# A change to a kernel

A Trainium2 kernel in raw Bass. Each change is traced through the code before it is run; then its result is given, and at the end why.

## The inputs

From the reference program:

~~~python
kernel_name = 'mk_conv_attn_hybrid_d2_conv_nhwc256_r4_6891e7'
~~~

The reference program's inputs, by name, type and shape:

~~~text
x: float32 [32, 16, 16, 64]
L0_conv_w_q: float32 [1, 1, 64, 256]
L0_conv_w_k: float32 [1, 1, 64, 256]
L0_conv_w_v: float32 [1, 1, 64, 256]
L0_conv_w_local: float32 [3, 3, 256, 256]
L0_conv_b_local: float32 [256]
L0_conv_w_out: float32 [1, 1, 256, 64]
L0_conv_b_out: float32 [64]
L1_attn_gamma: float32 [64]
L1_attn_beta: float32 [64]
L1_attn_Wq: float32 [64, 256]
L1_attn_Wk: float32 [64, 256]
L1_attn_Wv: float32 [64, 256]
L1_attn_Wg: float32 [64, 256]
L1_attn_bg: float32 [256]
L1_attn_Wo: float32 [256, 64]
L1_attn_bo: float32 [64]
L1_ffn_router_w: float32 [8, 64]
L1_ffn_w1: float32 [8, 682, 64]
L1_ffn_w2: float32 [8, 64, 682]
L1_ffn_w3: float32 [8, 682, 64]
~~~

## The kernel

This version passes the check below. Parts that the changes do not touch are left out, as marked.

~~~python
from contextlib import ExitStack
import concourse.bass as bass
from concourse import mybir
F32 = mybir.dt.float32
F32R = mybir.dt.float32r
ALU = mybir.AluOpType
ACT = mybir.ActivationFunctionType
AX = mybir.AxisListType
P = 128
BATCH, SIDE, C = 32, 16, 64
L = SIDE * SIDE
TOK = BATCH * L
# ... lines 13 to 19 left out
class Steps:
    def __init__(self, engine, sem, per=0):
        self.engine, self.sem, self.per = engine, sem, per
        self.base, self.n = 0, 0
    def round(self, i):
        assert self.per == 0 or self.n in (0, self.per), (self.n, self.per)
        self.base, self.n = i * self.per, 0
# ... lines 27 to 29 left out
    def settle(self):
        self.engine.wait_ge(self.sem, self.base + self.n)
    def then(self, ins):
        self.did(ins)
        self.settle()
class Shared:
    pass
def allocate(nc, ctx):
    def sb(name, shape, dt=F32):
        return ctx.enter_context(nc.sbuf_tensor(name, shape, dt))
    s = Shared()
    s.ident = sb("ident", [P, P])
    s.x1 = sb("residual", [P, TILES, C])
    s.mean_of_group = sb("mean_of_group", [P, P])
    s.fold = sb("fold", [P, C])
    return s
def constants(nc, s, sem):
    done, filled = sem("constants_done"), sem("constants_filled")
    with nc.Block() as block:
        @block.gpsimd
        def _(eng):
            eng.memset(s.ident[:, :], 0.0).then_inc(filled, 1)
            eng.wait_ge(filled, 1)
            eng.affine_select(out=s.ident[:, :], in_=s.ident[:, :], compare_op=ALU.not_equal, fill=1.0,
                              base=0, pattern=[[-1, P]], channel_multiplier=1).then_inc(done, 1)
            eng.memset(s.mean_of_group[:, :], 1.0 / (2 * L)).then_inc(done, 1)
            eng.memset(s.fold[:, :], 0.0).then_inc(filled, 1)
            for half in range(2):
                eng.wait_ge(filled, 2 + half)
                eng.affine_select(out=s.fold[:, :], in_=s.fold[:, :], compare_op=ALU.not_equal, fill=1.0,
                                  base=-half * C, pattern=[[-1, C]], channel_multiplier=1).then_inc(filled, 1)
            eng.wait_ge(filled, 4)
            eng.wait_ge(done, 2)
def conv_weights(nc, ctx, s, a, sem):
    def sb(name, shape, dt=F32):
        return ctx.enter_context(nc.sbuf_tensor(name, shape, dt))
    s.score_w = sb("score_w", [P, 2, 2, C])
    s.value_w = sb("value_w", [P, 2, 2, 2, C])
    s.tap_w = sb("tap_w", [P, TAPS, 2, C], F32R)
    s.conv_bias = sb("conv_bias", [P, 1])
    with ExitStack() as own:
        def tmp(name, shape, dt=F32):
            return own.enter_context(nc.sbuf_tensor(name, shape, dt))
# ... lines 73 to 88 left out
        with nc.Block() as block:
# ... lines 90 to 157 left out
            def _(eng):
# ... lines 159 to 164 left out
                eng.tensor_tensor(s.conv_bias[0:C, :], psB[0:C, 1, 256:257], b_out[:, :], ALU.add).then_inc(dve_did, 1)
# ... lines 166 to 169 left out
def group_norm(nc, s, sem):
    with ExitStack() as own:
        def tmp(name, shape, dt=F32):
            return own.enter_context(nc.sbuf_tensor(name, shape, dt))
# ... lines 174 to 187 left out
        def spread(t):
            return t[:, :, :].unsqueeze(3).to_broadcast([P, BATCH, groups, 2])
        with nc.Block() as block:
            @block.tensor
            def _(eng):
                eng.wait_ge(x_in, 16 * 2 * WIN)
                for k, t in enumerate((x, sq)):
                    for q in range(PARTS):
                        if k == 1:
                            eng.wait_ge(squares, 1)
                        for h in range(2):
                            first = 2 * q * per + h
                            last = eng.matmul(ps[:, k, q, :], s.mean_of_group[:, :], t[:, first:2 * (q + 1) * per:2, :],
# ... lines 201 to 209 left out
            def _(eng):
                mine = Steps(eng, dve_did)
                for q in range(PARTS):
                    eng.wait_ge(sums, q + 1)
                    mine.did(eng.tensor_reduce(mean[:, q * per:(q + 1) * per, :],
                                               ps[:, 0, q, :].rearrange("p (b g e) -> p b g e", g=groups, e=2), AX.X, ALU.add))
# ... lines 216 to 219 left out
                for q in range(PARTS):
                    eng.wait_ge(sums, PARTS + q + 1)
                    mine.did(eng.tensor_reduce(var[:, q * per:(q + 1) * per, :],
                                               ps[:, 1, q, :].rearrange("p (b g e) -> p b g e", g=groups, e=2), AX.X, ALU.add))
                mine.settle()
                eng.tensor_scalar(var[:, :, :], var[:, :, :], 1e-5, None, ALU.add).then_inc(var_ready, 1)
# ... lines 226 to 228 left out
                for h in range(2):
                    eng.tensor_tensor(half(s.xn, h), half(x, h), spread(rstd), ALU.mult).then_inc(normed, 1)
def newton(eng, mine, y, v, t):
    mine.then(eng.tensor_tensor(t, y, y, ALU.mult))
    mine.then(eng.tensor_tensor(t, t, v, ALU.mult))
    mine.then(eng.tensor_scalar(t, t, -0.5, 1.5, ALU.mult, ALU.add))
    mine.then(eng.tensor_tensor(y, y, t, ALU.mult))
def conv_attention(nc, s, a, sem):
    with ExitStack() as own:
        def tmp(name, shape, dt=F32):
            return own.enter_context(nc.sbuf_tensor(name, shape, dt))
# ... lines 240 to 273 left out
        def there(n):
            return sym(n) or 0 <= n < BATCH
        def rows(half):
            return slice(half * C, (half + 1) * C)
        with nc.Block() as block:
            @block.sync
            def _(eng):
# ... lines 281 to 283 left out
                def stage(n, par):
                    wait(eng, turned_n, n - 1)
                    eng.dma_start(staged[par][:, :, :], s.xn[:, bass.ds(2 * n, 2), :]).then_inc(staged_n[par], 16)
# ... lines 287 to 293 left out
            def _(eng):
# ... lines 295 to 302 left out
                def padded(n, par):
                    eng.wait_ge(xw_n, n + 1)
                    wait(eng, conv_n, n - 1)
                    for t in range(2):
                        eng.tensor_tensor(interior(par, t), squares(par, t),
                                          one[:, 0:1].unsqueeze(2).unsqueeze(3).to_broadcast([P, WIN, 2, WIN]), ALU.mult).then_inc(hi_n, 1)
# ... lines 309 to 312 left out
                def normalize(n, e):
# ... lines 314 to 316 left out
                    eng.tensor_tensor(probs[e][:, :, :], shifted[e][:, :, :],
                                      rden[e][:, :].unsqueeze(2).to_broadcast([P, HEADS, WTOK]), ALU.mult).then_inc(prob_n, 1)
# ... lines 319 to 410 left out
            def _(eng):
# ... lines 412 to 431 left out
                def evict(n):
                    eng.wait_ge(o_n, n + 1)
                    eng.activation(s.conv[:, bass.ds(n * L, L)], ps_c[:, 0:L], ACT.Identity, bias=s.conv_bias[:, 0:1]).then_inc(evict_n, 1)
# ... lines 435 to 454 left out
            def _(eng):
# ... lines 456 to 465 left out
                def maximum(n, e):
                    eng.wait_ge(s_n, n + 1)
                    eng.tensor_reduce(mx[e][:, :], scores(e), AX.X, ALU.max).then_inc(max_n, 1)
                def shift(n, e):
                    eng.wait_ge(max_n, 2 * n + e + 1)
                    wait(eng, prob_n, 2 * n + e - 1)
                    eng.tensor_tensor(shifted[e][:, :, :], scores(e),
                                      mx[e][:, :].unsqueeze(2).to_broadcast([P, HEADS, WTOK]), ALU.subtract).then_inc(sub_n, 1)
                def sums(n, e):
                    eng.wait_ge(exp_n, 2 * n + e + 1)
                    eng.tensor_reduce(den[e][:, :], shifted[e][:, :, :], AX.X, ALU.add).then_inc(den_n, 1)
# ... lines 477 to 495 left out
def axial_weights(nc, s, a, sem):
    with ExitStack() as own:
        def tmp(name, shape, dt=F32):
            return own.enter_context(nc.sbuf_tensor(name, shape, dt))
        raw = tmp("proj_raw", [P, 4, HC])
        loads, kept, scaled, split_n = sem("proj_loads"), sem("kept_loads"), sem("proj_scaled"), sem("proj_split")
        with nc.Block() as block:
# ... lines 503 to 520 left out
            def _(eng):
                eng.wait_ge(loads, 16 * 8)
                eng.tensor_scalar(raw[:, 0, :], raw[:, 0, :], D ** -0.5 * L ** -0.5, None, ALU.mult).then_inc(scaled, 1)
# ... lines 524 to 532 left out
def sym(n):
    return not isinstance(n, int)
def wait(eng, semaphore, n):
    if sym(n) or n > 0:
        eng.wait_ge(semaphore, n)
# ... lines 538 to 543 left out
def ln_center(eng, mine, b, center_n):
    mine.then(eng.tensor_reduce(b.sum[:, :], b.x[:, :, :], AX.X, ALU.add))
    mine.then(eng.tensor_scalar(b.sum[:, :], b.sum[:, :], 1.0 / C, None, ALU.mult))
    eng.tensor_tensor(b.xc[:, :, :], b.x[:, :, :], b.sum[:, :].unsqueeze(2).to_broadcast([P, PAIR, C]), ALU.subtract).then_inc(center_n, 1)
def ln_variance(eng, mine, b, sq_n, sq_wait, var_n):
    eng.wait_ge(sq_n, sq_wait)
    mine.then(eng.tensor_reduce(b.var[:, :], b.sq[:, :, :], AX.X, ALU.add))
    eps = 1e-5
    eng.tensor_scalar(b.var[:, :], b.var[:, :], (1 + eps) / C, eps * eps, ALU.mult, ALU.add).then_inc(var_n, 1)
def ln_scale(eng, mine, b, roots_n, root_wait, center_n):
# ... lines 554 to 557 left out
    mine.then(eng.tensor_tensor(b.xc[:, :, :], b.xc[:, :, :], b.rstd[:, :].unsqueeze(2).to_broadcast([P, PAIR, C]), ALU.mult))
# ... lines 559 to 566 left out
def axial_scores(nc, s, sem):
    with ExitStack() as own:
        def tmp(name, shape, dt=F32):
            return own.enter_context(nc.sbuf_tensor(name, shape, dt))
# ... lines 571 to 598 left out
        with nc.Block() as block:
            @block.gpsimd
            def _(eng):
# ... lines 602 to 605 left out
                def keep(m):
                    eng.wait_ge(res_n, m + 1)
                    eng.tensor_copy(s.x1[:, bass.ds(m * PAIR, PAIR), :], b.x[:, :, :]).then_inc(kept_n, 1)
                def body(m, par, half, norms, projects):
                    if norms:
                        wait(eng, f_n, m - 1)
                        eng.tensor_copy(staged[par][:, :, :], by_position[:, bass.ds(4 * PAIR * m, 4 * PAIR), :]).then_inc(staged_n, 1)
                    if projects:
                        keep(m - 1)
# ... lines 615 to 631 left out
            def _(eng):
# ... lines 633 to 648 left out
                def project(g):
# ... lines 650 to 652 left out
                    for m in range(4):
                        for k in range(2):
                            last = eng.matmul(ps_qk[m][:, :], s.proj[k][:, m // 2, (m % 2) * P:(m % 2 + 1) * P],
                                              s.xt[:, bass.ds(g * GTOK, GTOK)], start=(k == 0), stop=(k == 1))
# ... lines 657 to 665 left out
                def body(m, par, half, norms, projects):
# ... lines 667 to 671 left out
                    if sym(m) or m >= 3:
# ... lines 673 to 684 left out
            def _(eng):
# ... lines 686 to 691 left out
                def body(m, par, half, norms, projects):
                    if projects:
                        for j in range(2):
                            eng.wait_ge(x_n, 2 * m - 1 + j)
                            eng.activation(s.xt[:, bass.ds((2 * m - 2 + j) * GTOK, GTOK)], ps_x[j][:, :], ACT.Copy).then_inc(xt_n, 1)
# ... lines 697 to 714 left out
            def _(eng):
# ... lines 716 to 721 left out
                def body(m, par, half, norms, projects):
# ... lines 723 to 725 left out
                    if norms:
# ... lines 727 to 729 left out
                        eng.tensor_tensor(b.x[:, :, :], s.x1[:, bass.ds(m * PAIR, PAIR), :],
                                          ps_f[:, :].rearrange("p (t c) -> p t c", t=PAIR), ALU.add).then_inc(res_n, 1)
# ... lines 732 to 742 left out
                    if norms:
                        mine.then(eng.tensor_tensor(b.xc[:, :, :], b.xc[:, :, :], s.gamma[:, :].unsqueeze(1).to_broadcast(wide), ALU.mult))
                        eng.tensor_tensor(b.xc[:, :, :], b.xc[:, :, :], s.beta[:, :].unsqueeze(1).to_broadcast(wide), ALU.add).then_inc(z_n, 1)
# ... lines 746 to 757 left out
                mine.then(eng.tensor_reduce(top[:, :], att[:, :, :], AX.X, ALU.max))
                eng.tensor_tensor(att[:, :, :], att[:, :, :], top[:, :].unsqueeze(2).to_broadcast([P, 2, BATCH]), ALU.subtract).then_inc(top_n, 1)
                eng.wait_ge(exp_n, 1)
                mine.then(eng.tensor_reduce(den[:, :], att[:, :, :], AX.X, ALU.add))
                mine.then(eng.reciprocal(top[:, :], den[:, :]))
                mine.then(eng.tensor_tensor(att[:, :, :], att[:, :, :], top[:, :].unsqueeze(2).to_broadcast([P, 2, BATCH]), ALU.mult))
# ... lines 764 to 769 left out
def axial_values(nc, s, sem):
    with ExitStack() as own:
        def tmp(name, shape, dt=F32):
            return own.enter_context(nc.sbuf_tensor(name, shape, dt))
# ... lines 774 to 792 left out
        with nc.Block() as block:
            @block.gpsimd
            def _(eng):
                def body(g, par):
                    wait(eng, g_n, 2 * (g - par))
                    eng.tensor_copy(xs[par][:, :], s.xt[:, bass.ds(g * GTOK, GTOK)].bitcast(F32)).then_inc(xs_n, 1)
                by_groups(eng, body)
            @block.tensor
            def _(eng):
# ... lines 802 to 840 left out
                def body(m, par, this, before):
                    if this:
                        values(m, par)
                    if before:
# ... lines 845 to 848 left out
                    if before:
# ... lines 850 to 852 left out
            def _(eng):
                def body(g, par, this, before):
# ... lines 855 to 867 left out
            def _(eng):
                def body(g, par, this, before):
# ... lines 870 to 875 left out
                    if before:
                        for m in range(2):
                            eng.wait_ge(t_n, 2 * g + m - 1)
                            eng.wait_ge(g_c, 2 * g + m - 1)
                            eng.tensor_tensor(og[1 - par][:, m, :], ps_t[m][:, :], gate[1 - par][:, m, :], ALU.mult).then_inc(og_n, 1)
                        eng.wait_ge(r_n, g)
                        wait(eng, res_n, g - 1)
                        eng.tensor_tensor(biased[:, :, :], ps_r[:, 0:GROUP * C].rearrange("p (t c) -> p t c", c=C),
                                          s.bo[:, :].unsqueeze(1).to_broadcast([P, GROUP, C]), ALU.add).then_inc(biased_n, 1)
                        eng.wait_ge(biased_n, g)
                        tiles = s.x1[:, bass.ds((g - 1) * GROUP, GROUP), :]
                        eng.tensor_tensor(tiles, tiles, biased[:, :, :], ALU.add).then_inc(res_n, 1)
                rounds(eng, body)
EXPERTS, HID = 8, 682
HCHUNK, HCHUNKS = 114, 6
HPAD = HCHUNK * HCHUNKS
PAIRS_OF_CHUNKS = HCHUNKS // 2
SLOT = 512
FTILES = 2 * TOK // SLOT + EXPERTS - 1
SLOTS = FTILES * SLOT
EXPERT_ROWS = TOK // SLOT
R = SLOT // P
ROW = C + 2
def expert_weights(nc, s, a, sem):
    with ExitStack() as own:
        def tmp(name, shape, dt=F32):
            return own.enter_context(nc.sbuf_tensor(name, shape, dt))
        w13 = [tmp(f"w13_in{i}", [HCHUNK, HCHUNKS, 2, C]) for i in range(2)]
# ... lines 904 to 909 left out
        HALF = HCHUNKS // 2
        with nc.Block() as block:
            @block.gpsimd
            def _(eng):
                for i in range(2):
                    eng.memset(w13[i][:, HCHUNKS - 1], 0.0).then_inc(zeroed, 1)
                    eng.memset(w2[i][:, HID:HPAD], 0.0).then_inc(zeroed, 1)
                for t in range(TILES):
                    for k in range(2):
                        eng.indirect_dma_start(s.slot_x[:, :], bass.IndirectOffsetOnAxis(s.slot[k][:, t:t + 1], 0),
# ... lines 920 to 922 left out
            def _(eng):
                eng.wait_ge(zeroed, 4)
                whole = (HCHUNKS - 1) * HCHUNK
                for e in range(EXPERTS):
# ... lines 927 to 929 left out
                    for m, name in enumerate(("w1", "w3")):
                        w = a[f"L1_ffn_{name}"][e]
                        eng.dma_start(w13[i][:, 0:HCHUNKS - 1, m, :], w[0:whole, :].rearrange("(k p) c -> p k c", p=HCHUNK)).then_inc(in_n[i], 16)
                        eng.dma_start(w13[i][0:HID - whole, HCHUNKS - 1, m, :], w[whole:HID, :]).then_inc(in_n[i], 16)
                    eng.dma_start(w2[i][:, 0:HID], a["L1_ffn_w2"][e]).then_inc(in_n[i], 16)
            @block.tensor
            def _(eng):
                for e in range(EXPERTS):
# ... lines 938 to 948 left out
                    for k in range(HCHUNKS):
# ... lines 950 to 952 left out
            def _(eng):
                for e in range(EXPERTS):
# ... lines 955 to 958 left out
                    eng.activation(s.w2[:, e, :, :], ps_2[i][0:HCHUNK, 0:HCHUNKS * C].rearrange("p (k c) -> p k c", c=C),
                                   ACT.Copy).then_inc(w2_n, 1)
            @block.vector
            def _(eng):
                for e in range(EXPERTS):
                    eng.wait_ge(turned, 3 * e + 2)
                    eng.tensor_copy(s.w13[:, e, HALF * HCHUNK:HPAD], ps[1][e % 2][:, 0:HALF * HCHUNK]).then_inc(second_n, 1)
def route(nc, s, a, sem):
    with ExitStack() as own:
        def tmp(name, shape, dt=F32):
            return own.enter_context(nc.sbuf_tensor(name, shape, dt))
        mean, var, rstd, root = (tmp(f"rt_{n}", [P, TILES]) for n in ("mean", "var", "rstd", "root_of_var"))
        sq = [tmp(f"rt_sq{i}", [P, QTILES, C]) for i in range(2)]
        hl = [tmp(f"rt_hl{i}", [P, QTILES, P]) for i in range(2)]
        xt = [tmp(f"rt_xt{i}", [P, GTOK]) for i in range(2)]
        probs, work = tmp("rt_probs", [P, TILES, EXPERTS]), tmp("rt_work", [P, TILES, EXPERTS])
        pick = [tmp(f"rt_pick{k}", [P, TILES, EXPERTS]) for k in range(2)]
        number = tmp("rt_number", [P, EXPERTS])
        best = [tmp(f"rt_best{k}", [P, TILES]) for k in range(2)]
        small = tmp("rt_small", [P, TILES])
        before, ones = tmp("rt_before", [P, P]), tmp("rt_ones", [P, P])
        total, ahead = tmp("rt_total", [P, EXPERTS, TILES]), tmp("rt_ahead", [P, EXPERTS, TILES])
        one_row = tmp("rt_one_row", [P, TILES])
        step = tmp("rt_step", [P, EXPERT_ROWS])
        over = tmp("rt_over", [P, EXPERTS, EXPERT_ROWS])
        count, end, start = tmp("rt_count", [P, EXPERTS]), tmp("rt_end", [P, EXPERTS]), tmp("rt_start", [P, EXPERTS])
        slot_f = tmp("rt_slot_f", [P, TILES])
# ... lines 986 to 991 stand in the diff
        center_n, sq_n, var_n, root_n, z_n, hi_n, lo_n, x_n, xt_n, l_n, twin_n = (
            sem(f"rt_{n}") for n in ("center", "sq", "var", "root", "z", "hi", "lo", "x", "xt", "logit", "second_rows"))
        const_n, max_n, exp_n, picked_n, ranked_n, slots_n, zero_n = (
            sem(f"rt_{n}") for n in ("const", "max", "exp", "picked", "ranked", "slots", "zero_slots"))
        rw_n = sem("rt_router_loads")
        filled_n, ids_n = sem("rt_filled"), sem("rt_ids")
        blank = tmp("rt_blank", [P, R, ROW])
        def quarter(q):
            return slice(q * QTILES, (q + 1) * QTILES)
        with nc.Block() as block:
            @block.sync
            def _(eng):
                for half in range(2):
                    eng.dma_start(s.router[half * C:(half + 1) * C, :], a["L1_ffn_router_w"].rearrange("e c -> c e"),
                                  allow_slow_non_contiguous=True).then_inc(rw_n, 16)
                eng.wait_ge(filled_n, 2)
                eng.dma_start(s.slot_x[:, :].rearrange("(k p r) c -> p k (r c)", p=P, r=R),
                              blank[:, :, :].rearrange("p r c -> p (r c)").unsqueeze(1).to_broadcast([P, FTILES, R * ROW])).then_inc(zero_n, 16)
# ... lines 1010 to 1012 left out
                eng.dma_start(s.summed[TOK:TOK + SLOT, :].rearrange("(p r) c -> p r c", p=P), blank[:, :, 0:C]).then_inc(zero_n, 16)
                eng.wait_ge(zero_n, 16 * 6)
            @block.gpsimd
            def _(eng):
                eng.memset(blank[:, :, :], 0.0).then_inc(filled_n, 1)
                eng.wait_ge(filled_n, 1)
                for q in range(4):
                    wait(eng, ids_n, q)
                    eng.iota(s.rows[0][q * BATCH:(q + 1) * BATCH, :, C + 1].bitcast(mybir.dt.int32), pattern=[[4, TILES]], base=q,
                             channel_multiplier=L).then_inc(ids_n, 1)
                eng.wait_ge(ids_n, 4)
                eng.tensor_copy(s.rows[1][:, :, C + 1].bitcast(mybir.dt.int32), s.rows[0][:, :, C + 1].bitcast(mybir.dt.int32)).then_inc(ids_n, 1)
                eng.wait_ge(filled_n, 1)
                eng.iota(blank[:, :, C + 1].bitcast(mybir.dt.int32), pattern=[[1, R]], base=TOK, channel_multiplier=R).then_inc(filled_n, 1)
                eng.memset(ones[:, :], 1.0).then_inc(const_n, 1)
                eng.memset(one_row[:, :], 1.0).then_inc(const_n, 1)
                eng.wait_ge(const_n, 2)
                eng.affine_select(out=before[:, :], in_=ones[:, :], compare_op=ALU.is_gt, fill=0.0, base=0,
                                  pattern=[[1, P]], channel_multiplier=-1).then_inc(const_n, 1)
                for t, n, by in ((number, EXPERTS, 1), (step, EXPERT_ROWS, SLOT), (tile_no, FTILES, 1)):
                    eng.iota(t[:, :], pattern=[[by, n]], base=0, channel_multiplier=0,
                             allow_small_or_imprecise_dtypes=True).then_inc(const_n, 1)
                eng.wait_ge(ids_n, 5)
            @block.tensor
            def _(eng):
                eng.wait_ge(rw_n, 32)
                def logits(g):
                    eng.wait_ge(xt_n, g + 1)
                    for t in range(GROUP):
                        tile = g * GROUP + t
                        last = eng.matmul(ps_l[:, tile * EXPERTS:(tile + 1) * EXPERTS], xt[g % 2][:, t * P:(t + 1) * P], s.router[:, :],
                                          start=True, stop=True)
                    last.then_inc(l_n, 1)
                for g in range(GROUPS):
                    q, place = divmod(g, QTILES // GROUP)
                    if place == 0:
                        eng.wait_ge(hi_n, q + 1)
                        eng.wait_ge(lo_n, q + 1)
                    wait(eng, xt_n, g - 1)
                    for t in range(GROUP):
                        last = eng.transpose(ps_x[g % 2][:, t * P:(t + 1) * P], hl[q % 2][:, place * GROUP + t, :], s.ident[:, :])
# ... lines 1054 to 1060 left out
                eng.matmul(ps_p[:, :], before[:, :], chosen, start=True, stop=True)
                eng.matmul(ps_c[:, :], ones[:, :], chosen, start=True, stop=True).then_inc(ranked_n, 1)
            @block.scalar
            def _(eng):
                def square(q):
                    wait(eng, var_n, q - 1)
                    eng.wait_ge(center_n, q + 1)
                    eng.activation(sq[q % 2][:, :, :], s.rows[0][:, quarter(q), 0:C], ACT.Square).then_inc(sq_n, 1)
# ... lines 1069 to 1075 left out
                for q in range(QUARTERS):
# ... lines 1077 to 1079 left out
                    eng.activation(root[:, quarter(q)], var[:, quarter(q)], ACT.Sqrt).then_inc(root_n, 1)
# ... lines 1081 to 1086 left out
                    eng.activation(hl[q % 2][:, :, 0:C].bitcast(F32R), s.rows[0][:, quarter(q), 0:C], ACT.Copy).then_inc(hi_n, 1)
                    eng.activation(s.rows[1][:, quarter(q), 0:C], s.rows[0][:, quarter(q), 0:C], ACT.Copy).then_inc(twin_n, 1)
# ... lines 1089 to 1097 left out
            def _(eng):
                mine = Steps(eng, sem("rt_norm_dve"))
                def over_channels(t, q):
                    return t[:, quarter(q)].unsqueeze(2).to_broadcast([P, QTILES, C])
                def center(q):
                    x, m = s.x1[:, quarter(q), :], mean[:, quarter(q)]
                    mine.then(eng.tensor_reduce(m, x, AX.X, ALU.add))
                    mine.then(eng.tensor_scalar(m, m, 1.0 / C, None, ALU.mult))
                    eng.tensor_tensor(s.rows[0][:, quarter(q), 0:C], x, over_channels(mean, q), ALU.subtract).then_inc(center_n, 1)
                center(0)
                center(1)
                for q in range(QUARTERS):
                    v, r, t = var[:, quarter(q)], rstd[:, quarter(q)], root[:, quarter(q)]
                    eng.wait_ge(sq_n, q + 1)
                    mine.then(eng.tensor_reduce(v, sq[q % 2][:, :, :], AX.X, ALU.add))
                    eng.tensor_scalar(v, v, 1.0 / C, 1e-5, ALU.mult, ALU.add).then_inc(var_n, 1)
# ... lines 1114 to 1118 left out
                    eng.tensor_tensor(s.rows[0][:, quarter(q), 0:C], s.rows[0][:, quarter(q), 0:C], over_channels(rstd, q),
                                      ALU.mult).then_inc(z_n, 1)
                    eng.wait_ge(hi_n, q + 1)
                    eng.tensor_tensor(hl[q % 2][:, :, C:2 * C], s.rows[0][:, quarter(q), 0:C], hl[q % 2][:, :, 0:C],
                                      ALU.subtract).then_inc(lo_n, 1)
                logits = ps_l[:, :].rearrange("p (t e) -> p t e", e=EXPERTS)
                wide = [P, TILES, EXPERTS]
                mine = Steps(eng, sem("rt_pick_dve"))
                def over_experts(t):
                    return t[:, :].unsqueeze(2).to_broadcast(wide)
                def over_tokens(t):
                    return t[:, :].unsqueeze(1).to_broadcast(wide)
                eng.wait_ge(l_n, GROUPS)
                eng.wait_ge(const_n, 6)
                mine.then(eng.tensor_reduce(small[:, :], logits, AX.X, ALU.max))
                eng.tensor_tensor(work[:, :, :], logits, over_experts(small), ALU.subtract).then_inc(max_n, 1)
                eng.wait_ge(exp_n, 1)
                mine.then(eng.tensor_reduce(small[:, :], work[:, :, :], AX.X, ALU.add))
                mine.then(eng.reciprocal(small[:, :], small[:, :]))
                mine.then(eng.tensor_tensor(probs[:, :, :], work[:, :, :], over_experts(small), ALU.mult))
                for k in range(2):
                    mine.then(eng.tensor_reduce(best[k][:, :], probs[:, :, :], AX.X, ALU.max))
                    mine.then(eng.tensor_tensor(work[:, :, :], probs[:, :, :], over_experts(best[k]), ALU.is_lt))
                    mine.then(eng.tensor_scalar(work[:, :, :], work[:, :, :], float(EXPERTS), None, ALU.mult))
                    mine.then(eng.tensor_tensor(work[:, :, :], work[:, :, :], over_tokens(number), ALU.add))
                    mine.then(eng.tensor_reduce(small[:, :], work[:, :, :], AX.X, ALU.min))
                    mine.then(eng.tensor_tensor(pick[k][:, :, :], over_tokens(number), over_experts(small), ALU.is_equal))
                    if k == 0:
                        mine.then(eng.tensor_scalar(work[:, :, :], pick[0][:, :, :], 2.0, None, ALU.mult))
                        mine.then(eng.tensor_tensor(probs[:, :, :], probs[:, :, :], work[:, :, :], ALU.subtract))
                eng.tensor_tensor(work[:, :, :], pick[0][:, :, :], pick[1][:, :, :], ALU.add).then_inc(picked_n, 1)
                mine.then(eng.tensor_tensor(small[:, :], best[0][:, :], best[1][:, :], ALU.add))
                mine.then(eng.tensor_scalar(small[:, :], small[:, :], 1e-9, None, ALU.add))
                mine.then(eng.reciprocal(small[:, :], small[:, :]))
                for k in range(2):
                    mine.did(eng.tensor_tensor(s.rows[k][:, :, C], best[k][:, :], small[:, :], ALU.mult))
                eng.wait_ge(ranked_n, 1)
                mine.then(eng.tensor_copy(total[:, :, :], ps_c[:, :].rearrange("p (t e) -> p e t", e=EXPERTS)))
                for e in range(EXPERTS):
                    mine.did(eng.tensor_tensor_scan(ahead[:, e, :], one_row[:, :], total[:, e, :], 0.0, ALU.mult, ALU.add))
                mine.settle()
                mine.then(eng.tensor_tensor(over[:, :, :], ahead[:, :, TILES - 1:TILES].to_broadcast([P, EXPERTS, EXPERT_ROWS]),
                                            step[:, :].unsqueeze(1).to_broadcast([P, EXPERTS, EXPERT_ROWS]), ALU.is_gt))
                mine.then(eng.tensor_reduce(count[:, :], over[:, :, :], AX.X, ALU.add))
                mine.then(eng.tensor_tensor_scan(end[:, :], one_row[:, 0:EXPERTS], count[:, :], 0.0, ALU.mult, ALU.add))
                mine.then(eng.tensor_tensor(start[:, :], end[:, :], count[:, :], ALU.subtract))
                mine.then(eng.tensor_scalar(start[:, :], start[:, :], float(SLOT), None, ALU.mult))
                mine.then(eng.tensor_tensor(ahead[:, :, :], ahead[:, :, :], total[:, :, :], ALU.subtract))
                mine.then(eng.tensor_tensor(ahead[:, :, :], ahead[:, :, :], start[:, :].unsqueeze(2).to_broadcast([P, EXPERTS, TILES]), ALU.add))
                mine.then(eng.tensor_tensor(probs[:, :, :], ps_p[:, :].rearrange("p (t e) -> p t e", e=EXPERTS),
                                            ahead[:, :, :].rearrange("p e t -> p t e"), ALU.add))
                for k in range(2):
                    mine.then(eng.tensor_tensor(work[:, :, :], probs[:, :, :], pick[k][:, :, :], ALU.mult))
                    mine.then(eng.tensor_reduce(slot_f[:, :], work[:, :, :], AX.X, ALU.add))
                    eng.tensor_copy(s.slot[k][:, :], slot_f[:, :]).then_inc(slots_n, 1)
                    eng.wait_ge(slots_n, k + 1)
                mine.then(eng.tensor_tensor(past[:, :, :], tile_no[:, :].unsqueeze(2).to_broadcast([P, FTILES, EXPERTS]),
                                            end[:, :].unsqueeze(1).to_broadcast([P, FTILES, EXPERTS]), ALU.is_ge))
# ... lines 1177 to 1182 stand in the diff
            return own.enter_context(nc.sbuf_tensor(name, shape, dt))
        I32, U32 = mybir.dt.int32, mybir.dt.uint32
        x = [tmp(f"ex_x{i}", [P, R, C + ROW]) for i in range(4)]
        gate = [tmp(f"ex_gate{i}", [P, R]) for i in range(4)]
        number = [tmp(f"ex_number{i}", [P, R], I32) for i in range(4)]
        xt = [tmp(f"ex_xt{i}", [P, SLOT]) for i in range(2)]
        w13 = [tmp(f"ex_w13_{i}", [P, HPAD]) for i in range(2)]
        w2 = [tmp(f"ex_w2_{i}", [HCHUNK, HCHUNKS, C]) for i in range(2)]
        act = [tmp(f"ex_act{i}", [HCHUNK, SLOT]) for i in range(2)]
        h = [tmp(f"ex_h{i}", [HCHUNK, HCHUNKS, SLOT]) for i in range(2)]
        y = tmp("ex_y", [P, SLOT])
        both = tmp("ex_both_halves", [P, R, C])
        paced = tmp("ex_paced_by", [P, 2])
        out = [tmp(f"ex_out{i}", [P, R, C]) for i in range(2)]
        def bank(name):
            return own.enter_context(nc.psum_tensor(name, [P, 512], F32))
        ps_x, ps_o = bank("ex_ps_x"), bank("ex_ps_o")
        ps_y, ps_1, ps_3 = ([bank(f"ex_ps_{n}{i}") for i in range(2)] for n in "y13")
        x_in = [sem(f"ex_x_in{i}") for i in range(4)]
        gate_n, x_n, xt_n, w13_n, w2_n, h1_n, h3_n, act_n, h_n, y_n, yc_n, o_n, both_n, oc_n = (
            sem(f"ex_{n}") for n in ("gate", "x", "xt", "w13", "w2", "h1", "h3", "act", "h", "y", "y_copied", "o", "o_halves", "o_copied"))
        added, paced_n = sem("ex_added"), sem("ex_paced")
        slot_x = s.slot_x[:, :].rearrange("(k p r) c -> k p r c", p=P, r=R)
        LAST = FTILES - 1
        ROUNDS = (FTILES - 4 - 1) // 4
        def run(eng, body, rounds=ROUNDS):
            for k in range(4):
                body(k, k, 0)
            with eng.Fori(1, rounds + 1) as i:
                for u in range(4):
                    body(4 * i + u, u, i)
            for k in range(4 + 4 * rounds, FTILES):
                body(k, k % 4, k // 4)
        def after(k, n):
            return sym(k) or k >= n
        def before_last(k):
            return sym(k) or k < LAST
        def half(i):
            return slice(i * C, (i + 1) * C)
        with nc.Block() as block:
            @block.sync
            def _(eng):
                def load(k, buf):
                    rows = slot_x[bass.ds(k, 1)].rearrange("o p r c -> (o p) r c")
                    eng.dma_start(x[buf][:, :, C:C + ROW], rows).then_inc(x_in[buf], 16)
                    eng.dma_start(x[buf][:, :, 0:C], rows[:, :, 0:C]).then_inc(x_in[buf], 16)
                def body(k, buf, quarter):
                    if sym(k) or k + 4 <= LAST:
                        eng.wait_ge(gate_n, k + 1)
                        eng.wait_ge(x_n, k + 1)
                        load(k + 4, buf)
                for k in range(4):
                    load(k, k)
                run(eng, body, ROUNDS - 1)
            @block.gpsimd
            def _(eng):
# ... lines 1239 to 1245 stand in the diff
                def scatter(k, buf):
                    for j in range(R):
                        eng.indirect_dma_start(s.summed[:, :], bass.IndirectOffsetOnAxis(number[buf][:, j:j + 1].bitcast(U32), 0),
                                               out[buf % 2][:, j, :], None, compute_op=ALU.add).then_inc(added, 16)
                def body(k, buf, quarter):
                    if after(k, 2):
                        wait_result(k - 2)
                        scatter(k - 2, (buf - 2) % 4)
                run(eng, body)
                for k in (LAST - 1, LAST):
                    wait_result(k)
                    scatter(k, k % 4)
                eng.wait_ge(added, 16 * R * FTILES)
            @block.tensor
            def _(eng):
                def turn_in(k, buf, quarter):
                    eng.wait_ge(x_in[buf], 32 * (quarter + 1))
                    wait(eng, xt_n, k)
                    for r in range(R):
                        last = eng.transpose(ps_x[:, r * P:(r + 1) * P], x[buf][:, r, 0:2 * C], s.ident[:, :])
                    last.then_inc(x_n, 1)
                def hidden(k, par, c):
                    if c == 0:
                        eng.wait_ge(xt_n, k + 1)
                        eng.wait_ge(w13_n, k + 1)
                    wait(eng, act_n, HCHUNKS * k + c - 1)
                    wait(eng, h_n, HCHUNKS * k + c - 1)
                    for i, (ps, done) in enumerate(((ps_1, h1_n), (ps_3, h3_n))):
                        eng.matmul(ps[c % 2][0:HCHUNK, :], w13[par][half(i), c * HCHUNK:(c + 1) * HCHUNK], xt[par][half(i), :],
                                   start=True, stop=True).then_inc(done, 1)
                def product(k, par):
                    eng.wait_ge(w2_n, k + 1)
                    wait(eng, yc_n, k - 1)
                    for pair in range(PAIRS_OF_CHUNKS):
                        eng.wait_ge(h_n, HCHUNKS * k + 2 * pair + 2)
# ... lines 1281 to 1285 left out
                def turn_out(k):
                    eng.wait_ge(yc_n, k + 1)
                    wait(eng, both_n, k)
                    for r in range(R):
                        last = eng.transpose(ps_o[:, r * P:(r + 1) * P], y[:, r * P:(r + 1) * P], s.ident[:, :])
                    last.then_inc(o_n, 1)
                def body(k, buf, quarter):
                    par = buf % 2
                    for c in range(HCHUNKS):
                        hidden(k, par, c)
                        if c == 1 and after(k, 1):
                            product(k - 1, 1 - par)
                        if c == 2:
                            if after(k, 2):
                                turn_out(k - 2)
                            if before_last(k):
                                turn_in(k + 1, (buf + 1) % 4, quarter + (buf + 1) // 4)
                turn_in(0, 0, 0)
                run(eng, body)
                turn_out(LAST - 1)
                product(LAST, LAST % 2)
                turn_out(LAST)
            @block.scalar
            def _(eng):
# ... lines 1310 to 1312 left out
                def weights(k, par):
                    e = eng.value_load(s.owner[0:1, bass.ds(k, 1)], min_val=0, max_val=EXPERTS - 1)
                    eng.activation(w2[par][:, :, :], s.w2[:, bass.ds(e, 1)].rearrange("p o k c -> p (o k) c"),
# ... lines 1316 to 1320 left out
                def body(k, buf, quarter):
                    par = buf % 2
                    for c in range(HCHUNKS):
                        eng.wait_ge(h1_n, HCHUNKS * k + c + 1)
                        wait(eng, h_n, HCHUNKS * k + c - 1)
                        eng.activation(act[c % 2][:, :], ps_1[c % 2][0:HCHUNK, :], ACT.Silu).then_inc(act_n, 1)
                        if c == 1:
                            weights(k, par)
                        if c == 2:
                            if after(k, 1):
                                copy_y(k - 1, 1 - par)
                            if before_last(k):
                                across(k + 1, 1 - par)
                across(0, 0)
                run(eng, body)
                copy_y(LAST, LAST % 2)
            @block.vector
            def _(eng):
                def weights(k, par):
                    e = eng.value_load(s.owner[0:1, bass.ds(k, 1)], min_val=0, max_val=EXPERTS - 1)
                    eng.tensor_scalar(w13[par][:, :], s.w13[:, bass.ds(e, 1), :].rearrange("p o n -> p (o n)"),
                                      1.0, None, ALU.mult).then_inc(w13_n, 1)
                def keep(k, buf, quarter):
                    wait(eng, added, 16 * R * (k - 3))
                    eng.wait_ge(x_in[buf], 32 * (quarter + 1))
                    eng.tensor_copy(gate[buf][:, :], x[buf][:, :, 2 * C])
                    eng.tensor_copy(number[buf][:, :], x[buf][:, :, 2 * C + 1].bitcast(I32)).then_inc(gate_n, 1)
                def result(k, buf):
                    eng.wait_ge(o_n, k + 1)
                    wait(eng, oc_n, k)
                    eng.tensor_reduce(both[:, :, :], ps_o[:, :].rearrange("p (r i c) -> p r c i", i=2, c=C), AX.X, ALU.add).then_inc(both_n, 1)
                    eng.wait_ge(both_n, k + 1)
                    wait(eng, added, 16 * R * (k - 1))
                    eng.tensor_tensor(out[buf % 2][:, :, :], both[:, :, :],
                                      gate[buf][:, :].unsqueeze(2).to_broadcast([P, R, C]), ALU.mult).then_inc(oc_n, 1)
                def body(k, buf, quarter):
                    par = buf % 2
                    for c in range(HCHUNKS):
                        eng.wait_ge(act_n, HCHUNKS * k + c + 1)
                        eng.wait_ge(h3_n, HCHUNKS * k + c + 1)
                        if c == 0:
                            wait(eng, y_n, k - 1)
# ... lines 1363 to 1374 stand in the diff
def finish(nc, s, out, sem):
    copied = sem("output_copied")
    with nc.Block() as block:
        @block.sync
        def _(eng):
            eng.dma_start(out.rearrange("b r c e -> (b r c) e"), s.summed[0:TOK, :]).then_inc(copied, 16)
            eng.wait_ge(copied, 16)
def hybrid_block(nc, a, out):
    with ExitStack() as ctx:
        def sem(name):
            return ctx.enter_context(nc.semaphore(name))
        s = allocate(nc, ctx)
        constants(nc, s, sem)
        with ExitStack() as upto_layer2:
            def sb(name, shape, dt=F32):
                return upto_layer2.enter_context(nc.sbuf_tensor(name, shape, dt))
            s.conv = sb("conv_out", [P, TOK])
            with ExitStack() as layer1:
                s.xn = layer1.enter_context(nc.sbuf_tensor("gn_xn", [P, TILES, C], F32))
                s.gn_x, s.gn_x_in = layer1.enter_context(nc.sbuf_tensor("gn_x", [P, TILES, C], F32)), sem("gn_x_in")
                s.x1_in = sem("residual_in")
                conv_weights(nc, layer1, s, a, sem)
                group_norm(nc, s, sem)
                conv_attention(nc, s, a, sem)
            s.xt = sb("norm_T", [P, TOK], F32R)
            s.proj = [sb(f"proj{k}", [P, 4, HC], F32R) for k in range(2)]
            s.wo, s.bo, s.bg = sb("wo_sb", [P, 2, C]), sb("bo_sb", [P, C]), sb("bg_sb", [P, 2])
            s.gamma, s.beta = sb("gamma_sb", [P, C]), sb("beta_sb", [P, C])
            s.att_w = sb("att_w", [P, HEADS, P])
            axial_weights(nc, s, a, sem)
            axial_scores(nc, s, sem)
            axial_values(nc, s, sem)
        def sb(name, shape, dt=F32):
# ... lines 1408 to 1413 stand in the diff
        s.slot_x = nc.dram_tensor("slot_x", [SLOTS, ROW], F32, kind="Internal").ap()
        s.summed = nc.dram_tensor("summed", [TOK + SLOT, C], F32, kind="Internal").ap()
        with ExitStack() as dispatch:
            s.rows = [dispatch.enter_context(nc.sbuf_tensor(f"rows{k}", [P, TILES, ROW], F32)) for k in range(2)]
            route(nc, s, a, sem)
            expert_weights(nc, s, a, sem)
        experts(nc, s, sem)
        finish(nc, s, out, sem)
_INS = ['x', 'L0_conv_w_q', 'L0_conv_w_k', 'L0_conv_w_v', 'L0_conv_w_local', 'L0_conv_b_local', 'L0_conv_w_out',
        'L0_conv_b_out', 'L1_attn_gamma', 'L1_attn_beta', 'L1_attn_Wq', 'L1_attn_Wk', 'L1_attn_Wv', 'L1_attn_Wg',
        'L1_attn_bg', 'L1_attn_Wo', 'L1_attn_bo', 'L1_ffn_router_w', 'L1_ffn_w1', 'L1_ffn_w2', 'L1_ffn_w3']
_OUTS = [((BATCH, SIDE, SIDE, C), 'float32')]
def kernel(**inputs):
    import numpy as _np
    import concourse.bacc as _bacc
# ... lines 1429 to 1441 left out
~~~

## The check

Each version is built for the chip and then run in the instruction-level simulator with its race detector on. The run must end, and the outputs must be finite and agree with the reference within bounds. A version can fail by a data race, a semaphore race, a deadlock, NaN or inf, wrong values, a read of memory that it has not written, or a refusal by the build. The simulator fills memory that was never written with NaN and refuses most reads of bytes that still belong to an earlier tile. The race detector takes semaphore waits and drains, with what follows from them, as order. Queue order serves between TensorE's matmuls and transposes, except in the row-tile case below; on another engine it does not order a compute instruction's write after an earlier compute instruction's read, whatever the distance. It also counts as data races, when nothing orders them, two engines on one PSUM bank and 32-partition quadrant, reads included; two matmuls from different row tiles of one tiling mode into one bank and quadrant; and two Pool instructions in which different Q7 cores both read or both write the same 16 partitions, the cores being counted from each operand's start partition. A wait on an engine's compute instruction covers its earlier compute instructions. Most reads of SBUF or PSUM bytes last written under another tensor's name are refused, padding included.

## Change 1, to the kernel above

~~~diff
--- before.py
+++ after.py
@@ -986,6 +986,7 @@
         tile_no = tmp("rt_tile_no", [P, FTILES])
         past = tmp("rt_past", [P, FTILES, EXPERTS])
         owner = tmp("rt_owner", [P, FTILES])
+        others = tmp("rt_others", [P, FTILES])
         def bank(name):
             return own.enter_context(nc.psum_tensor(name, [P, 512], F32))
         ps_x, ps_l, ps_p, ps_c = [bank(f"rt_ps_x{i}") for i in range(2)], bank("rt_ps_l"), bank("rt_ps_p"), bank("rt_ps_c")
@@ -1177,6 +1178,10 @@
                 mine.then(eng.tensor_reduce(owner[:, :], past[:, :, :], AX.X, ALU.add))
                 mine.then(eng.tensor_scalar(owner[:, :], owner[:, :], float(EXPERTS - 1), None, ALU.min))
                 mine.then(eng.tensor_copy(s.owner[:, :], owner[:, :]))
+                mine.then(eng.tensor_tensor(past[:, :, :], past[:, :, :], count[:, :].unsqueeze(1).to_broadcast([P, FTILES, EXPERTS]), ALU.mult))
+                mine.then(eng.tensor_reduce(others[:, :], past[:, :, :], AX.X, ALU.add))
+                mine.then(eng.tensor_scalar(others[:, :], others[:, :], 16.0 * R, 1.0, ALU.mult, ALU.max))
+                mine.then(eng.tensor_copy(s.others[:, :], others[:, :]))
 def experts(nc, s, sem):
     with ExitStack() as own:
         def tmp(name, shape, dt=F32):
@@ -1239,7 +1244,9 @@
                 eng.memset(paced[:, :], 1.0).then_inc(paced_n, 1)
                 eng.wait_ge(paced_n, 1)
                 def wait_result(k):
-                    wait(eng, added, 16 * R * k)
+                    if sym(k) or k > 0:
+                        earlier = eng.value_load(s.others[0:1, bass.ds(k, 1)], min_val=1, max_val=16 * R * FTILES)
+                        eng.wait_ge(added, earlier)
                     eng.wait_ge(paced_n, k + 1)
                     eng.wait_ge(oc_n, k + 1)
                     eng.tensor_tensor(paced[:, 1:2], paced[:, 0:1], paced[:, 0:1], ALU.mult).then_inc(paced_n, 1)
@@ -1363,12 +1370,11 @@
                         eng.tensor_tensor(h[par][:, c, :], act[c % 2][:, :], ps_3[c % 2][0:HCHUNK, :], ALU.mult).then_inc(h_n, 1)
                         if c == 1 and before_last(k):
                             weights(k + 1, 1 - par)
-                        if c == 2 and before_last(k):
-                            keep(k + 1, (buf + 1) % 4, quarter + (buf + 1) // 4)
+                        if c == HCHUNKS - 1:
+                            keep(k, buf, quarter)
                         if c == 3 and after(k, 2):
                             result(k - 2, (buf - 2) % 4)
                 weights(0, 0)
-                keep(0, 0, 0)
                 run(eng, body)
                 result(LAST - 1, (LAST - 1) % 4)
                 result(LAST, LAST % 4)
@@ -1408,6 +1414,7 @@
             return ctx.enter_context(nc.sbuf_tensor(name, shape, dt))
         s.slot = [sb(f"slot{k}", [P, TILES], mybir.dt.uint32) for k in range(2)]
         s.owner = sb("owner", [P, FTILES], mybir.dt.int32)
+        s.others = sb("adds_of_other_experts", [P, FTILES], mybir.dt.int32)
         s.router = sb("router", [P, EXPERTS])
         s.w13 = sb("w13", [P, EXPERTS, HPAD])
         s.w2 = sb("w2_sb", [HCHUNK, EXPERTS, HCHUNKS, C])
~~~

### Trace

1. Hunks in order.
   - Hunk 1 adds the scratch tile `others`, [P, 39] F32, in `route`.
   - Hunk 2 adds four Vector instructions after the copy to `s.owner`. They touch `past`, `count`, `others` and `s.others`.
   - Hunk 3 changes `wait_result` on Pool. The wait on `added` takes a loaded value in place of 16·R·k.
   - Hunk 4 moves `keep` on Vector from tile k+1 at c == 2 to tile k at c == 5, and drops `keep(0, 0, 0)`.
   - Hunk 5 adds `s.others`, [P, 39] int32.

2. Constants. SLOT = 512, P = 128, so R = 4. TOK = 32·256 = 8192, so FTILES = 2·8192/512 + 8 − 1 = 39 and LAST = 38. `ROUNDS = (39-4-1)//4 = 8`: k runs 0..3, then 4..35, then 36..38. Each tile's scatter makes four increments of 16, which is 64 per tile. The two new tiles cost 156 bytes per partition each before any padding, so the growth is small.

3. Does the new arithmetic race or read unwritten bytes? `past` is last read by the reduce into `owner`, which is inside `mine.then`, so the in-place multiply follows a settled read. `count` was written under `mine.then` and is not reused on a printed line. Each new instruction is settled before the next. `others` is written by the reduce, and `s.others` by the last copy over all 39 columns, F32 to int32. Pool reads `s.others[0:1, k]` in a later Block, and `mine.then` waits for the copy inside `route`. All operands are SBUF on Vector with broadcast inputs of matching shape. This closes.

4. What value results? `past[k, e]` is 1 where k >= end[e]. Multiplied by count[e] and summed, it gives the tiles of all experts finished before tile k, which is the first tile S of k's expert. The value is max(64·S, 1). If expert 0 has four tiles, tiles 1, 2 and 3 get 1, and tiles 4 up to expert 1's last get 256. The largest possible value is 64·39 = 2496, equal to `max_val`, and the smallest is 1, equal to `min_val`. S <= k, so the value never exceeds the 64·k increments already issued. The changed wait cannot deadlock.

5. Are rows of different tiles of one expert disjoint? `pick[0]` and `pick[1]` are different experts, because 2.0 is subtracted from the first winner. A token therefore occurs once per expert. Padding rows carry `base=TOK` plus p·R + r and lie only in an expert's last tile, or in tiles past all experts. Within an expert the token rows do not collide.

6. Do the trailing tiles collide? With T used tiles and T < 38, tiles T and T+1 are both blank. Both scatter to rows TOK + p·4 + r of `s.summed`, and both wait for 64·T only. Tile T+1 can be issued while tile T's accumulates are in flight on the same rows. Under the old wait of 64·(T+1) they were ordered. The values added are 0, so numbers do not suffer, but the accesses are unordered. This depends on T, which comes from the data.

7. `keep` after the move. Does `gate[buf]` get overwritten too early? `keep(k)` writes the buffer that `result(k-4)` read. At c == 3 of the same body, `result(k-2)` executes `wait(eng, oc_n, k)` with its own index, so oc_n >= k−2, which covers result(k−4) at count k−3. `result(k)` runs in body k+2, after `keep(k)`. The data is there through `eng.wait_ge(x_in[buf], 32 * (quarter + 1))`, the same quarter that `turn_in` uses for k.

8. Does the move starve the loader? `load(k+4)` waits for gate_n >= k+1, which comes at the end of body k. Tensor needs x_in for k+4 only in body k+3. There is no cycle. The last tile, 38, gets its `keep` in body 38, and results 37 and 38 follow the run. gate_n has one increment per tile, as before. `scatter(k)` reads `number[buf]` after oc_n >= k+1, whose increment comes from an instruction after `keep(k)`. This closes.

9. Which increments can meet Pool's new wait? `scatter(0)` issues four DMAs, each `.then_inc(added, 16)`, with no wait between them. Then `wait_result(1)` runs `eng.wait_ge(added, earlier)`. If expert 0 has at least two tiles, earlier = 1. Nothing has waited for those four DMAs, so any of them may raise `added` past 1. The old value, 64, needed all four. For a later tile k > S of a later expert, 64·S was already met when tile S waited with exactly 64·S issued, so that wait is unambiguous.

10. The Vector waits on `added` were not changed. Do they still mean what they did? `result(k)` has `wait(eng, added, 16 * R * (k - 1))`, which must cover scatter k−2, the last reader of `out[buf % 2]`. Before the change, scatter k−1 was issued only after 64·(k−1) had arrived, so the count came from tiles 0..k−2 alone. Take k = 2 with expert 0 owning tiles 0 and 1. The wait is 64. Pool has issued scatter 0 and, after seeing 1, may issue scatter 1, since oc_n >= 2 and paced_n >= 2 need no scatter to complete. Eight DMAs are then in flight for 128 increments. A count of 64 can be, for example, three DMAs of tile 0 plus one of tile 1.

11. Does queue order rescue it? The Trainium skill's DMA page says that completion of DMAs on one queue is not ordered, and that two in flight on one semaphore can satisfy a wait for the first through the second's engine completions. It recommends one semaphore per in-flight slot. `added` is one semaphore for all of them. After a false pass, Vector's multiply writes `out[0]` while scatter 0 may still read it.

12. `keep(k)` with `wait(eng, added, 16 * R * (k - 3))` protects `number[buf]`, which scatter k−4 read. With several tiles of one expert outstanding, this count is open to the same mixing. Through the unchanged `oc_n` chain, results up to k−2 precede `keep(k)`, so scatters k−3 and k−2 may be in flight with k−4. The final `eng.wait_ge(added, 16 * R * FTILES)` needs every increment and is sound.

13. How sure is the case of an expert with two tiles? 16384 assignments over 8 experts average 2048, or four tiles each. Some expert must own at least two, since 32 tiles or more are needed for eight experts. Expert 0 having more than 512 is very likely but rests on data. The ambiguity of step 10 arises for any expert with consecutive tiles.

14. Ranking. The earliest fault is on `added`: Pool's wait for 1 at tile 1, then Vector's wait for 64 in `result(2)`, both reachable by different scatters' increments. The overwrite of `out` and the blank tiles' collision in `s.summed` come later or as consequences, and would be reported as data races if the semaphore ambiguity were not caught first. The arithmetic, the bounds and the moved `keep` otherwise hold. The forecast is a semaphore race, with a data race as the next candidate.

Verdict before the run: it fails with a semaphore race (chance of passing: 12 in 100).

### Result

The version failed with a semaphore race.

~~~text
SemaphoreRace: Pool (I-4313) waits for semaphore $236 ex_added >= 1, which can be met by Pool (I-4292) (incremented it to 16) and also by Pool (I-4301) (incremented it to 64): on hardware the wait may pass after either.
~~~

## Trying a fix

Step 9 found this fault: `wait_result(1)` waits at I-4313 for `ex_added >= 1`, which I-4292 (to 16) or I-4301 (to 64) may meet. Steps 10 and 12 name Vector's same ambiguity, step 6 the blank tiles' collision. Repair: one primed semaphore per `out` buffer, and ordered blank tiles.

~~~diff
--- before.py
+++ after.py
@@ -1179,7 +1179,14 @@
                 mine.then(eng.tensor_scalar(owner[:, :], owner[:, :], float(EXPERTS - 1), None, ALU.min))
                 mine.then(eng.tensor_copy(s.owner[:, :], owner[:, :]))
+                mine.then(eng.tensor_tensor(owner[:, :], past[:, :, EXPERTS - 1], tile_no[:, :], ALU.mult))
                 mine.then(eng.tensor_tensor(past[:, :, :], past[:, :, :], count[:, :].unsqueeze(1).to_broadcast([P, FTILES, EXPERTS]), ALU.mult))
                 mine.then(eng.tensor_reduce(others[:, :], past[:, :, :], AX.X, ALU.add))
-                mine.then(eng.tensor_scalar(others[:, :], others[:, :], 16.0 * R, 1.0, ALU.mult, ALU.max))
+                mine.then(eng.tensor_tensor(others[:, :], others[:, :], owner[:, :], ALU.max))
+                mine.then(eng.tensor_tensor(others[:, :], others[:, :], tile_no[:, :], ALU.is_ge))
+                mine.then(eng.tensor_scalar(others[:, :], others[:, :], 16.0 * R, None, ALU.mult))
+                for first in range(2):
+                    mine.then(eng.tensor_scalar(owner[:, first:FTILES:2], tile_no[:, first:FTILES:2], 8.0 * R,
+                                                16.0 - 8.0 * R * (2 - first), ALU.mult, ALU.add))
+                mine.then(eng.tensor_tensor(others[:, :], others[:, :], owner[:, :], ALU.add))
                 mine.then(eng.tensor_copy(s.others[:, :], others[:, :]))
 def experts(nc, s, sem):
@@ -1199,4 +1206,5 @@
         both = tmp("ex_both_halves", [P, R, C])
         paced = tmp("ex_paced_by", [P, 2])
+        primed = tmp("ex_primed", [P, 2, 2])
         out = [tmp(f"ex_out{i}", [P, R, C]) for i in range(2)]
         def bank(name):
@@ -1207,5 +1215,5 @@
         gate_n, x_n, xt_n, w13_n, w2_n, h1_n, h3_n, act_n, h_n, y_n, yc_n, o_n, both_n, oc_n = (
             sem(f"ex_{n}") for n in ("gate", "x", "xt", "w13", "w2", "h1", "h3", "act", "h", "y", "y_copied", "o", "o_halves", "o_copied"))
-        added, paced_n = sem("ex_added"), sem("ex_paced")
+        added, paced_n = [sem(f"ex_added{i}") for i in range(2)], sem("ex_paced")
         slot_x = s.slot_x[:, :].rearrange("(k p r) c -> k p r c", p=P, r=R)
         LAST = FTILES - 1
@@ -1244,8 +1252,11 @@
                 eng.memset(paced[:, :], 1.0).then_inc(paced_n, 1)
                 eng.wait_ge(paced_n, 1)
-                def wait_result(k):
+                for i in range(2):
+                    eng.dma_start(primed[:, i, :], paced[:, :]).then_inc(added[i], 16)
+                    eng.wait_ge(added[i], 16)
+                def wait_result(k, par):
                     if sym(k) or k > 0:
-                        earlier = eng.value_load(s.others[0:1, bass.ds(k, 1)], min_val=1, max_val=16 * R * FTILES)
-                        eng.wait_ge(added, earlier)
+                        earlier = eng.value_load(s.others[0:1, bass.ds(k, 1)], min_val=16, max_val=16 + 16 * R * (FTILES // 2))
+                        eng.wait_ge(added[1 - par], earlier)
                     eng.wait_ge(paced_n, k + 1)
                     eng.wait_ge(oc_n, k + 1)
@@ -1254,14 +1265,15 @@
                     for j in range(R):
                         eng.indirect_dma_start(s.summed[:, :], bass.IndirectOffsetOnAxis(number[buf][:, j:j + 1].bitcast(U32), 0),
-                                               out[buf % 2][:, j, :], None, compute_op=ALU.add).then_inc(added, 16)
+                                               out[buf % 2][:, j, :], None, compute_op=ALU.add).then_inc(added[buf % 2], 16)
                 def body(k, buf, quarter):
                     if after(k, 2):
-                        wait_result(k - 2)
+                        wait_result(k - 2, buf % 2)
                         scatter(k - 2, (buf - 2) % 4)
                 run(eng, body)
                 for k in (LAST - 1, LAST):
-                    wait_result(k)
+                    wait_result(k, k % 2)
                     scatter(k, k % 4)
-                eng.wait_ge(added, 16 * R * FTILES)
+                for i in range(2):
+                    eng.wait_ge(added[i], 16 + 16 * R * ((FTILES + 1 - i) // 2))
             @block.tensor
             def _(eng):
@@ -1349,5 +1361,5 @@
                                       1.0, None, ALU.mult).then_inc(w13_n, 1)
                 def keep(k, buf, quarter):
-                    wait(eng, added, 16 * R * (k - 3))
+                    wait(eng, added[buf % 2], 8 * R * (k - buf % 2 - 2) + 16)
                     eng.wait_ge(x_in[buf], 32 * (quarter + 1))
                     eng.tensor_copy(gate[buf][:, :], x[buf][:, :, 2 * C])
@@ -1358,5 +1370,5 @@
                     eng.tensor_reduce(both[:, :, :], ps_o[:, :].rearrange("p (r i c) -> p r c i", i=2, c=C), AX.X, ALU.add).then_inc(both_n, 1)
                     eng.wait_ge(both_n, k + 1)
-                    wait(eng, added, 16 * R * (k - 1))
+                    wait(eng, added[buf % 2], 8 * R * (k - buf % 2) + 16)
                     eng.tensor_tensor(out[buf % 2][:, :, :], both[:, :, :],
                                       gate[buf][:, :].unsqueeze(2).to_broadcast([P, R, C]), ALU.mult).then_inc(oc_n, 1)
~~~

Scatter k is issued only after `result(k)` has waited for scatter k-2 on the same semaphore, so each count has one meaning; the priming 16 gives the lowest wait a settled increment. Pool's table adds 64 for an expert's first tile or a blank tile, so scatter k-1 is then complete. Counts end at 1296 and 1232. New risks are one more semaphore, the strided table arithmetic and the detector's view of neighbouring scatters in `s.summed`. A pass is likely. Chance of passing: 77 in 100.

The patched version passed the check.

The run confirms that the two primed semaphores and the table build and pass; the patched version was not run on a chip. The patch cures the fault: each count on `added[i]` now has one meaning, and neighbouring tiles of one expert may still overlap. It gives up overlap between blank tiles, and spends a semaphore and two small DMAs. The blank-tile hunk, the priming and Vector's waits were not tested alone.

## Why change 1 failed

In `wait_result(1)` Pool waits for a count of 1 while the four DMAs of `scatter(0)` are unwaited. The increments that the wait does not count are ordered neither after the wait nor after the one that it counts, so any of the four may meet it, as the message says. Before the change, tile k's threshold of 16·R·k needed every increment issued so far, and that wait kept Vector's counts unmixed too. The Trainium skill's DMA page reports the hazard of a shared semaphore on trn2. By it, the mixed count of step 10 may let Vector overwrite `out[0]` while the scatter of tile 0 still reads it, so on a chip the output could come out wrong.

The trace in hindsight. Step 9 decided it. Step 4 is false in "The largest possible value is 64·39 = 2496": `past` needs k >= end, with k at most 38, so the sum is at most 38 and the value at most 2432. The bound still holds. Step 14 is false where it says that both waits are reachable by different scatters' increments: Pool's wait for 1 can be met only by the four DMAs of `scatter(0)`, since `scatter(1)` is issued after it; only Vector's wait can mix two scatters. The mixed counts of steps 10 to 12 were not reported in a run; the patched version removes them with one semaphore per `out` buffer. Step 6's unordered blank tiles were not reported in a run either; the patched version makes each such tile wait for its predecessor.

To carry over. When a wait on a shared DMA semaphore is loosened so that more transfers may be in flight, check that each threshold still needs one definite set of increments, and recheck every other engine's wait on that semaphore.
